# A change to a kernel

A Trainium2 kernel in Tile for eight cores. Each change is traced through the code before it is run; then its result is given, and at the end why.

## The inputs

From the reference program:

~~~python
kernel_name = 'mk_flamingo_gated_d1_seqx_r8_caec54'
~~~

The reference program's inputs, by name, type and shape, before any split over the cores:

~~~text
x: bfloat16 [4, 256, 256]
ctx_1024: bfloat16 [4, 256, 128]
fside_BxSx2_0: bfloat16 [4, 256, 2]
g_xattn: bfloat16 [1]
g_ffn: bfloat16 [1]
L0_xattn_Wq: bfloat16 [256, 256]
L0_xattn_Wkv: bfloat16 [128, 512]
L0_xattn_Wout: bfloat16 [256, 256]
L0_xattn_bout: bfloat16 [256]
L0_ffn_router_weight: bfloat16 [64, 256]
L0_ffn_gate_up_proj: bfloat16 [64, 256, 192]
L0_ffn_down_proj: bfloat16 [64, 96, 256]
~~~

## The kernel

This version passes the check below.

~~~python
import numpy as np
from contextlib import ExitStack
import concourse.bass as bass
import concourse.tile as tile
from concourse import mybir
BF16 = mybir.dt.bfloat16
F16 = mybir.dt.float16
F32 = mybir.dt.float32
ALU = mybir.AluOpType
ACTF = mybir.ActivationFunctionType
PSUM = bass.MemoryType.PSUM
N_CORES = 8
CS = (slice(0, 192), slice(192, 256))
GROUPS = [list(range(N_CORES))]
E, I, D = 64, 96, 256
CAP = 128.0
SHIFT = -5.0
TWO_PI = float(2 * np.pi) * (1 - 2e-7)
MAGIC = 12582912.0
def input_shard_spec():
    return {
        "x": (("core_a", "core_b"), "hbm", None),
        "ctx_1024": (("core_a", "core_b"), None, None),
        "fside_BxSx2_0": (("core_a", "core_b"), None, None),
    }
def _consts():
    upper = np.triu(np.ones((128, 128), np.float16), 1)
    hmask = ((np.arange(128)[:, None] // 8) % 4 == np.arange(4)[None, :]).astype(np.float16)
    p, c = np.arange(128)[:, None], np.arange(8)[None, :]
    after = ((p > c) & (p < 8)).astype(np.float16)
    own = (p == c).astype(np.float16)
    return np.concatenate([upper, np.repeat(hmask, 128, axis=1), after, own], axis=1)
def kernel(tc: tile.TileContext, ins: dict, outs: list) -> None:
    nc = tc.nc
    out = outs[0]
    x, ctx, pos = ins["x"], ins["ctx_1024"], ins["fside_BxSx2_0"]
    wq, wkv = ins["L0_xattn_Wq"], ins["L0_xattn_Wkv"]
    wout, bout = ins["L0_xattn_Wout"], ins["L0_xattn_bout"]
    rw, gu, dn = ins["L0_ffn_router_weight"], ins["L0_ffn_gate_up_proj"], ins["L0_ffn_down_proj"]
    V, A, G = nc.vector, nc.scalar, nc.gpsimd
    with ExitStack() as st:
        st.enter_context(tc.manual_schedule(engines={mybir.EngineType.Activation, mybir.EngineType.DVE, mybir.EngineType.PE}))
        cp = st.enter_context(tc.tile_pool(name="const", bufs=1))
        wk = st.enter_context(tc.tile_pool(name="work", bufs=1))
        pt = st.enter_context(tc.tile_pool(name="ps_t", bufs=2, space=PSUM))
        po = st.enter_context(tc.tile_pool(name="ps_o", bufs=1, space=PSUM))
        pos_sb = cp.tile([128, 2, 2], BF16, name="pos_sb")
        nc.sync.dma_start(out=pos_sb[:], in_=pos[0, :, :].rearrange("(k p) c -> p k c", p=128))
        x_sb = cp.tile([128, D], BF16, name="x_sb")
        nc.sync.dma_start(out=x_sb[:], in_=x[0, :, :])
        ctx_sb = cp.tile([128, 2, 128], BF16, name="ctx_sb")
        nc.sync.dma_start(out=ctx_sb[:], in_=ctx[0, :, :].rearrange("(k p) c -> p k c", p=128))
        wkv_sb = cp.tile([128, 512], BF16, name="wkv_sb")
        nc.sync.dma_start(out=wkv_sb[:], in_=wkv[:, :])
        wq_sb = cp.tile([128, 2, D], BF16, name="wq_sb")
        nc.sync.dma_start(out=wq_sb[:], in_=wq[:, :].rearrange("(p j) c -> p j c", j=2))
        cst = cp.tile([128, 656], F16, name="cst")
        cdram = nc.inline_tensor(_consts(), name="kconst")
        nc.sync.dma_start(out=cst[:], in_=cdram[:, :])
        gts = cp.tile([128, 2], BF16, name="gts")
        nc.sync.dma_start(out=gts[:, 0:1], in_=ins["g_xattn"][:].unsqueeze(0).to_broadcast([128, 1]))
        nc.sync.dma_start(out=gts[:, 1:2], in_=ins["g_ffn"][:].unsqueeze(0).to_broadcast([128, 1]))
        wo_sb = cp.tile([128, 2, D], BF16, name="wo_sb")
        rw_sb = cp.tile([64, D], BF16, name="rw_sb")
        bo_sb = cp.tile([1, D], BF16, name="bo_sb")
        nc.sync.dma_start(out=wo_sb[:], in_=wout[:, :].rearrange("(j p) c -> p j c", p=128))
        nc.sync.dma_start(out=rw_sb[:], in_=rw[:, :])
        nc.sync.dma_start(out=bo_sb[:], in_=bout[:].unsqueeze(0))
        gu_sb, dn_sb = [], []
        for c in range(16):
            es = slice(4 * c, 4 * c + 4)
            g_ = cp.tile([128, 4, 2, 192], BF16, name=f"gu{c}")
            nc.sync.dma_start(out=g_[:], in_=gu[es, :, :].rearrange("e (p j) f -> p e j f", j=2))
            gu_sb.append(g_)
        dnv = dn[:, :, :].rearrange("e i h -> (e i) h").rearrange("(b p) h -> p b h", p=128)
        held = []
        for c in range(24):
            d_ = cp.tile([128, 2, D], BF16, name=f"dn{c}")
            ld = nc.sync.dma_start(out=d_[:], in_=dnv[:, 2 * c:2 * c + 2, :])
            dn_sb.append(d_)
            held.append(ld)
        upper = cst[:, 0:128]
        hm_full = cst[:, 128:640].rearrange("p (h q) -> p h q", h=4)
        A.preload_act_table_set("silu_and_others")
        zt = cp.tile([128, 256], BF16, name="zt")
        V.memset(zt[:], 0.0)
        QB = cp.tile([128, 2, 16, 128], F16, name="QB")
        V.memset(QB[:, 0], 0.0)
        V.memset(QB[:, 1, 0:11], 0.0)
        pid_v = nc.snap(nc.vector.partition_id())
        idb = cp.tile([128, 128], BF16, name="idb")
        G.memset(idb[:], 1.0)
        G.affine_select(out=idb[:], in_=idb[:], pattern=[[-1, 128]], compare_op=ALU.is_equal, fill=0.0, base=0, channel_multiplier=1)
        idh = cp.tile([128, 128], F16, name="idh")
        G.tensor_copy(idh[:], idb[:])
        ident = idh[:]
        oneb = cp.tile([1, 128], BF16, name="oneb")
        G.memset(oneb[:], 1.0)
        tiny = cp.tile([1, 16, 9], BF16, name="tiny")
        G.memset(tiny[:], 0.0)
        G.memset(tiny[:, :, 8:9], 1e-20)
        vaug = cp.tile([128, 2, 32, 9], F16, name="vaug")
        G.memset(vaug[:], 1.0)
        ones = cp.tile([128, 128], F16, name="ones")
        G.memset(ones[:], 1.0)
        G.memset(QB[:, 1, 11:16], 0.0)
        ps = ExitStack()
        pbig = ps.enter_context(tc.tile_pool(name="ps_s", bufs=2, space=PSUM))
        wz = pbig.tile([128, 224], F32, name="wz", tag="s")
        def warm(n, wz=wz):
            for _ in range(n):
                nc.tensor.matmul(wz[:], lhsT=zt[:, 0:128], rhs=zt[:, 0:224], start=True, stop=True)
        warm(16)
        ang = wk.tile([128, 2, 2, 2, 2, 2], F32, name="ang")
        pb = pos_sb[:].unsqueeze(3).to_broadcast([128, 2, 2, 2])
        for h_, fr in ((0, 1.0), (1, 0.01)):
            V.tensor_scalar(ang[:, :, 0, :, h_], pb, fr / (2 * np.pi), 0.0, ALU.mult, ALU.add)
            V.tensor_scalar(ang[:, :, 1, :, h_], pb, fr / (2 * np.pi), 0.25, ALU.mult, ALU.add)
        angf = ang[:].rearrange("a b c d e f -> a (b c d e f)")
        kk = wk.tile([128, 32], F32, name="kk")
        V.tensor_scalar(kk[:], angf, MAGIC, MAGIC, ALU.add, ALU.subtract)
        V.tensor_tensor(kk[:], angf, kk[:], ALU.subtract)
        sc = wk.tile([128, 2, 2, 8], F16, name="sc")
        A.activation(sc[:].rearrange("a b c d -> a (b c d)"), kk[:], ACTF.Sin, scale=TWO_PI)
        A.preload_act_table_set("natural_log_exp_and_others")
        def rstd(mv, nm):
            rs = wk.tile([128, 1], F32, name=f"rs_{nm}")
            lv = wk.tile([128, 1], F32, name=f"lv_{nm}")
            A.activation(lv[:], mv[:, 1:2], ACTF.Ln, bias=1e-5)
            A.activation(rs[:], lv[:], ACTF.Exp, scale=-0.5)
            return rs
        wkr = cp.tile([128, D], BF16, name="wkr")
        wk5 = wkv_sb[:, 0:D].rearrange("p (c r) -> p c r", r=2)
        wkr5 = wkr[:].rearrange("p (c r) -> p c r", r=2)
        G.tensor_scalar(wkr5[:, :, 0], wk5[:, :, 1], -1.0, 0.0, ALU.mult, ALU.add)
        G.tensor_copy(wkr5[:, :, 1], wk5[:, :, 0])
        wqr = cp.tile([128, 2, D], BF16, name="wqr")
        wq5 = wq_sb[:].rearrange("p j (c r) -> p (j c) r", r=2)
        wqr5 = wqr[:].rearrange("p j (c r) -> p (j c) r", r=2)
        G.tensor_scalar(wqr5[:, :, 0], wq5[:, :, 1], -1.0, 0.0, ALU.mult, ALU.add)
        G.tensor_copy(wqr5[:, :, 1], wq5[:, :, 0])
        st1 = wk.tile([128, 6], F32, name="st1")
        V.bn_stats(st1[:], x_sb[:])
        scx = wk.tile([128, 3, 2, 16, 8], F16, name="scx")
        V.tensor_copy(
            scx[:, 0:2].rearrange("p t s h d -> p (t s) h d"),
            sc[:].rearrange("p t s d -> p (t s) d").unsqueeze(2).to_broadcast([128, 4, 16, 8]))
        mv1 = wk.tile([128, 2], F32, name="mv1")
        V.bn_aggr(mv1[:], st1[:])
        xc = wk.tile([128, D], F16, name="xc")
        V.tensor_scalar(xc[:], x_sb[:], mv1[:, 0:1], None, ALU.subtract)
        rs1 = rstd(mv1, "1")
        pu = ps.enter_context(tc.tile_pool(name="ps_u", bufs=1, space=PSUM))
        cT_ps = pt.tile([128, 2, 128], BF16, name="cT_ps", tag="t")
        for k in range(2):
            nc.tensor.transpose(cT_ps[:, k, :], ctx_sb[:, k, :], idb[:])
        rp = cp.tile([128, 3, 2, 128], F16, name="rp")
        rpk_ps = pu.tile([128, 2, 2, 128], F16, name="rpk_ps", tag="u")
        for t in range(2):
            for s in range(2):
                nc.tensor.transpose(rpk_ps[:, t, s, :], scx[:, t, s].rearrange("p h d -> p (h d)"), ident)
        cT = cp.tile([128, 256], BF16, name="cT")
        V.tensor_copy(cT[:], cT_ps[:].rearrange("p k c -> p (k c)"))
        xT_ps = pt.tile([128, 2, 128], F16, name="xT_ps", tag="t")
        xcv = xc[:].rearrange("t (p j) -> t p j", j=2)
        for j in range(2):
            nc.tensor.transpose(xT_ps[:, j, :], xcv[:, :, j], ident)
        V.tensor_copy(rp[:, 0:2], rpk_ps[:])
        xT = wk.tile([128, 2, 128], F16, name="xT")
        V.tensor_copy(xT[:], xT_ps[:])
        scf = sc[:].rearrange("p t s d -> p t (s d)")
        V.tensor_scalar(scx[:, 2], scf[:, bass.ds(pid_v % 2, 1), :].rearrange("p t (s d) -> p (t s) d", d=8).unsqueeze(2).to_broadcast([128, 2, 16, 8]), rs1[:], None, ALU.mult)
        warm(0)
        kT = cp.tile([128, 2, 2, 128], F16, name="kT")
        qT = wk.tile([128, 2, 128], F16, name="qT")
        def k_mm(m):
            kps = pt.tile([128, 2, 2, 128], F32, name="kps", tag="t")
            for r_, w_ in ((0, wkr), (1, wkv_sb)):
                nc.tensor.matmul(kps[:, r_].rearrange("p t q -> p (t q)"), lhsT=w_[:, m * 128:(m + 1) * 128], rhs=cT[:], start=True, stop=True)
            return kps
        def k_mul(kps):
            kab = wk.tile([128, 2, 2, 128], F32, name="kab", tag="kab", bufs=2)
            V.tensor_tensor(kab[:], kps[:], rp[:, 0:2].rearrange("p t s q -> p s t q"), ALU.mult)
            return kab
        def k_add(m, kab, eng=V):
            eng.tensor_tensor(kT[:, m], kab[:, 0], kab[:, 1], ALU.add)
        def q_mul(qps):
            qab = wk.tile([128, 2, 128], F32, name="qab", tag="qab", bufs=2)
            V.tensor_tensor(qab[:], qps[:], rp[:, 2], ALU.mult)
            return qab
        def q_add(m, qab):
            V.tensor_tensor(qT[:, m], qab[:, 0], qab[:, 1], ALU.add)
        def q_mm(m):
            qps = pt.tile([128, 2, 128], F32, name="qps", tag="t")
            for r_, w_ in ((0, wqr), (1, wq_sb)):
                for j in range(2):
                    nc.tensor.matmul(qps[:, r_, :], lhsT=w_[:, j, m * 128:(m + 1) * 128], rhs=xT[:, j, :], start=(j == 0), stop=(j == 1))
            return qps
        def q_block(m, g, h0=0, h1=4):
            gs = slice(32 * g, 32 * g + 32)
            V.tensor_tensor(QB[gs, m, 4 * g + h0:4 * g + h1, :], qT[gs, m:m + 1, :].to_broadcast([32, h1 - h0, 128]), hm_full[gs, h0:h1], ALU.mult)
        kps = k_mm(0)
        vps = pu.tile([128, 2, 256], F32, name="vps", tag="u")
        for k in range(2):
            nc.tensor.matmul(vps[:, k, :], lhsT=cT[:, k * 128:(k + 1) * 128], rhs=wkv_sb[:, 256:512], start=True, stop=True)
        rpq_ps = pbig.tile([128, 2, 128], F16, name="rpq_ps", tag="s")
        for s in range(2):
            nc.tensor.transpose(rpq_ps[:, s, :], scx[:, 2, s].rearrange("p h d -> p (h d)"), ident)
        A.copy(rp[:, 2], rpq_ps[:])
        for k in range(2):
            A.copy(vaug[:, k, :, 0:8], vps[:, k, :].rearrange("p (h d) -> p h d", d=8))
        eg = wk.tile([128, 2], F32, name="eg")
        A.activation(eg[:], gts[:], ACTF.Exp, scale=2.0)
        qps = q_mm(0)
        warm(2)
        k_add(0, k_mul(kps), G)
        kps = k_mm(1)
        q_add(0, q_mul(qps))
        warm(1)
        qps = q_mm(1)
        wc = wk.tile([128, 2, D + 1], F32, name="wc")
        bc = wk.tile([1, D + 1], F32, name="bc")
        whl = cp.tile([128, 2, 2, D + 1], F16, name="whl")
        bhl = cp.tile([1, 2, D + 1], F16, name="bhl")
        junk = wk.tile([128, D], BF16, name="junk")
        for j in range(2):
            A.activation(junk[:], wo_sb[:, j, :], ACTF.Copy, scale=1.0 / D, accum_out=wc[:, j, D:D + 1])
        A.activation(junk[0:1], bo_sb[:], ACTF.Copy, scale=1.0 / D, accum_out=bc[:, D:D + 1])
        for j in range(2):
            G.tensor_scalar(wc[:, j, 0:D], wo_sb[:, j, :], wc[:, j, D:D + 1], 0.0, ALU.subtract, ALU.add)
        G.tensor_scalar(bc[:, 0:D], bo_sb[:], bc[:, D:D + 1], 0.0, ALU.subtract, ALU.add)
        for src, hi, lo in ((wc[:], whl[:, 0], whl[:, 1]), (bc[:], bhl[:, 0], bhl[:, 1])):
            G.tensor_copy(hi, src)
            G.tensor_tensor(lo, src, hi, ALU.subtract)
        xc32 = cp.tile([128, D], F32, name="xc32")
        G.tensor_scalar(xc32[:], x_sb[:], mv1[:, 0:1], 0.0, ALU.subtract, ALU.add)
        for h_ in (0, 2):
            q_block(0, 0, h_, h_ + 2)
        own = cp.tile([8, 128], F16, name="own")
        after = cp.tile([8, 1], F32, name="after")
        rT = cp.tile([128, 2, 64], BF16, name="rT")
        tg = cp.tile([128, 2], F32, name="tg")
        flag = cp.tile([1, 1], mybir.dt.int32, name="flag")
        def run(safe, ps, pbig, pu):
            ops = [pu.tile([128, 16, 9], F32, name="ops0", tag="u")]
            oat = lambda h: (ops[0], h) if h < 16 else (ops[1], h - 16) if h < 24 else (ops[2], h - 24)
            SCALE = float(1.0 / np.sqrt(np.float32(8)))
            rec = wk.tile([128, 32, 1], F32, name="rec")
            a32 = wk.tile([128, 32, 8], F32, name="a32")
            ahl = wk.tile([128, 2, 32, 8], F16, name="ahl")
            aT0 = wk.tile([128, 2, 128], F16, name="aT0")
            aT1 = [wk.tile([128, 128], F16, name=f"aT1{i_}") for i_ in range(2)]
            aT = [[aT0[:, 0, :], aT0[:, 1, :]], [aT1[0][:], aT1[1][:]]]
            def scores_fast(n):
                m, g = divmod(n, 4)
                sps = pbig.tile([128, 2, 512], F32, name="sps", tag="s")
                w = 2 if n == 0 else 4
                for h_ in range(0, 4, w):
                    for kt in range(2):
                        nc.tensor.matmul(sps[:, kt, 128 * h_:128 * (h_ + w)], lhsT=kT[:, m, kt, :], rhs=QB[:, m, 4 * g + h_:4 * g + h_ + w].rearrange("p h q -> p (h q)"), start=True, stop=True)
                pT = wk.tile([128, 2, 4, 128], F16, name="pT", tag="pT", bufs=3)
                A.activation(pT[:].rearrange("p k h q -> p k (h q)"), sps[:], ACTF.Exp, scale=SCALE, bias=SHIFT, saturate=True)
                return pT
            scores = scores_fast
            def scores_safe(n):
                m, g = divmod(n, 4)
                sps = pbig.tile([128, 2, 512], F32, name="sps", tag="s")
                for kt in range(2):
                    nc.tensor.matmul(sps[:, kt, :], lhsT=kT[:, m, kt, :], rhs=QB[:, m, 4 * g:4 * g + 4].rearrange("p h q -> p (h q)"), start=True, stop=True)
                ss = wk.tile([128, 2, 512], F32, name="ss")
                V.tensor_copy(ss[:], sps[:])
                mx = wk.tile([128, 1, 512], F32, name="mx")
                V.tensor_tensor(mx[:, 0], ss[:, 0], ss[:, 1], ALU.max)
                G.partition_all_reduce(mx[:, 0], mx[:, 0], 128, bass.bass_isa.ReduceOp.max)
                V.tensor_tensor(ss[:], ss[:], mx[:].to_broadcast([128, 2, 512]), ALU.subtract)
                pT = wk.tile([128, 2, 4, 128], F16, name="pT", tag="pT", bufs=3)
                A.activation(pT[:].rearrange("p k h q -> p k (h q)"), ss[:], ACTF.Exp, scale=SCALE)
                return pT
            if safe:
                A.preload_act_table_set("natural_log_exp_and_others")
                scores = scores_safe
            def pv(n, pT):
                if n in (0, 4, 6):
                    o_, nh = oat(4 * n)[0], (16, 8, 8)[(0, 4, 6).index(n)]
                    nc.tensor.matmul(o_[:].rearrange("p h d -> p (h d)"), lhsT=oneb[:], rhs=tiny[:, 0:nh].rearrange("p h d -> p (h d)"), start=True, stop=False)
                for h in range(4):
                    for kt in range(2):
                        nc.tensor.matmul(oat(4 * n + h)[0][:, oat(4 * n + h)[1], :], lhsT=pT[:, kt, h, :], rhs=vaug[:, kt, 4 * n + h, :], start=False, stop=(n in (3, 5, 7) and h == 3 and kt == 1))
            def norm(h0, h1):
                hm, n = slice(h0, h1), h1 - h0
                o_ = oat(h0)[0][:, oat(h0)[1]:oat(h0)[1] + n, :]
                V.reciprocal(rec[:, hm], o_[:, :, 8:9])
                V.tensor_tensor(ahl[:, 0, hm], o_[:, :, 0:8], rec[:, hm].to_broadcast([128, n, 8]), ALU.mult)
                V.tensor_tensor(a32[:, hm], o_[:, :, 0:8], rec[:, hm].to_broadcast([128, n, 8]), ALU.mult)
                V.tensor_tensor(ahl[:, 1, hm], a32[:, hm], ahl[:, 0, hm], ALU.subtract)
            def attn_T(m, lohi, cp_, dst):
                hm = slice(16 * m, 16 * m + 16)
                aT_ps = pt.tile([128, len(lohi), 128], F16, name="aT_ps", tag="t")
                for k, i_ in enumerate(lohi):
                    nc.tensor.transpose(aT_ps[:, k, :], ahl[:, i_, hm].rearrange("t h d -> t (h d)"), ident)
                cp_(dst.rearrange("p (k t) -> p k t", t=128), aT_ps[:])
            def attn_out(m, i_):
                for w_ in range(2 - i_):
                    nc.tensor.matmul(xo_ps[:], lhsT=aT[m][i_], rhs=whl[:, w_, m, :], start=(m == i_ == w_ == 0), stop=(m == 1 and i_ == 1))
            pTs = [scores(0)]
            if not safe:
                q_block(0, 1)
            pTs.append(scores(1))
            if not safe:
                kab = k_mul(kps)
                q_block(0, 2)
                qab = q_mul(qps)
                q_block(0, 3)
                k_add(1, kab)
                q_add(1, qab)
                for g in range(4):
                    q_block(1, g)
                V.tensor_copy(own[:], cst[0:8, bass.ds(pid_v + 648, 1)].to_broadcast([8, 128]))
                V.tensor_copy(after[:], cst[0:8, bass.ds(pid_v + 640, 1)])
            ops.append(po.tile([128, 8, 9], F32, name="ops1", tag="o"))
            for n in range(8):
                if n + 2 < 8:
                    pTs.append(scores(n + 2))
                if n == 5:
                    attn_T(0, (0, 1), V.tensor_copy, aT0[:].rearrange("p k t -> p (k t)"))
                if n == 7:
                    wz2 = pbig.tile([128, 224], F32, name="wz2", tag="s")
                    warm(4, wz2)
                pv(n, pTs[n])
                if n == 2 and not safe:
                    rT_ps = pt.tile([128, 2, 64], BF16, name="rT_ps", tag="t")
                    rwv = rw_sb[:].rearrange("e (p j) -> e p j", j=2)
                    for j in range(2):
                        nc.tensor.transpose(rT_ps[:, j, :], rwv[:, :, j], idb[0:64, 0:64])
                    V.tensor_copy(rT[:], rT_ps[:])
                if n == 3:
                    norm(0, 16)
                    if not safe:
                        V.tensor_scalar(eg[:], eg[:], 1.0, None, ALU.add)
                        V.reciprocal(eg[:], eg[:])
                        V.tensor_scalar(tg[:], eg[:], -2.0, 1.0, ALU.mult, ALU.add)
                if n == 5:
                    norm(16, 24)
                    ops.append(pu.tile([128, 8, 9], F32, name="ops2", tag="u"))
            xo_ps = po.tile([128, D + 1], F32, name="xo_ps", tag="o")
            attn_out(0, 0)
            norm(24, 32)
            for i_ in range(2):
                nc.tensor.matmul(xo_ps[:], lhsT=ones[0:1, :], rhs=bhl[:, i_, :], start=False, stop=False)
            attn_T(1, (0,), A.copy, aT[1][0])
            attn_out(0, 1)
            warm(1, wz2)
            attn_T(1, (1,), V.tensor_copy, aT[1][1])
            attn_out(1, 0)
            attn_out(1, 1)
            warm(5, wz2)
            xh = wk.tile([128, D], F16, name="xh")
            for j in range(2):
                V.scalar_tensor_tensor(xh[:, j::2], xo_ps[:, j:D:2], tg[:, 0:1], xc32[:, j::2], ALU.mult, ALU.add)
            sq = wk.tile([128, D], BF16, name="sq")
            ssq, lv2, rs2 = (wk.tile([128, 1], F32, name=n_) for n_ in ("ssq", "lv2", "rs2"))
            A.activation(sq[:], xh[:], ACTF.Square, accum_out=ssq[:])
            A.activation(lv2[:], ssq[:], ACTF.Ln, scale=1.0 / D, bias=1e-5)
            A.activation(rs2[:], lv2[:], ACTF.Exp, scale=-0.5)
            A.preload_act_table_set("silu_and_others")
            xhT, xlT = ([cp.tile([128, 128], F16, name=f"{n_}{j}") for j in range(2)] for n_ in ("xhT", "xlT"))
            def tr(src, dst):
                sv = src[:].rearrange("t (p j) -> t p j", j=2)
                t_ps = [pt.tile([128, 128], F16, name="t_ps", tag="t") for _ in range(2)]
                for j in range(2):
                    nc.tensor.transpose(t_ps[j][:], sv[:, :, j], ident)
                for j in range(2):
                    V.tensor_copy(dst[j][:], t_ps[j][:])
            tr(xh, xhT)
            x1c = cp.tile([128, D], F32, name="x1c")
            V.scalar_tensor_tensor(x1c[:], xo_ps[:, 0:D], tg[:, 0:1], xc32[:], ALU.mult, ALU.add)
            mn2 = wk.tile([128, 1], F32, name="mn2")
            V.scalar_tensor_tensor(mn2[:], xo_ps[:, D:D + 1], tg[:, 0:1], mv1[:, 0:1], ALU.mult, ALU.add)
            maskx = wk.tile([128, E + 32], F16, name="maskx")
            bad = wk.tile([128, 2, 32], F16, name="bad")
            G.tensor_scalar(bad[:, 0], rec[:, :, 0], 16.0, 0.0, ALU.is_gt, ALU.add)
            G.tensor_scalar(bad[:, 1], rec[:, :, 0], 1.0 / 60000.0, 0.0, ALU.is_lt, ALU.add)
            G.tensor_tensor(maskx[:, E:E + 32], bad[:, 0], bad[:, 1], ALU.add)
            mask = maskx[:, 0:E]
            xl = wk.tile([128, D], F16, name="xl")
            V.tensor_tensor(xl[:], x1c[:], xh[:], ALU.subtract)
            ps.close()
            pgs = ExitStack()
            pg = pgs.enter_context(tc.tile_pool(name="ps_g", bufs=5, space=PSUM))
            hu, hT = [], []
            def gate_up(c):
                gp = po.tile([128, 2, 192], F32, name="gp5", tag="o") if c == 5 else pg.tile([128, 2, 192], F32, name="gp", tag="g")
                for j in range(2):
                    nc.tensor.matmul(gp[:], lhsT=xhT[j][:], rhs=gu_sb[c // 2][:, 2 * (c % 2):2 * (c % 2) + 2, j, :], start=(j == 0), stop=(j == 1))
                sg = wk.tile([128, 2, 96], F16, name="sg", tag="sg", bufs=4)
                A.activation(sg[:], gp[:, :, 0:96], ACTF.Silu, scale=rs2[:])
                if c % 2 == 0:
                    hu.append(wk.tile([128, 4, 96], F16, name=f"hu{c // 2}"))
                return gp, sg
            def glu(c, gs_):
                gp, sg = gs_
                V.tensor_tensor(hu[c // 2][:, 2 * (c % 2):2 * (c % 2) + 2, :], gp[:, :, 96:192], sg[:], ALU.mult)
            hws = {}
            def gate(k):
                h_ = wk.tile([128, 4, 96], F16, name="hw", tag="hw", bufs=8)
                eng = G if k % 2 and k < 15 else V
                eng.tensor_tensor(h_[:], hu[k][:], wg[:, 4 * k:4 * k + 4].unsqueeze(2).to_broadcast([128, 4, 96]), ALU.mult)
                hws[k] = h_
            def turn(k):
                t_ps = pt.tile([128, 3, 128], F16, name="hT_ps", tag="t")
                hf_ = hws.pop(k)[:].rearrange("p e f -> p (e f)")
                for b in range(3):
                    nc.tensor.transpose(t_ps[:, b, :], hf_[:, 128 * b:128 * b + 128], ident)
                o_ = wk.tile([128, 3, 128], F16, name=f"hT{k}")
                A.copy(o_[:], t_ps[:])
                hT.append(o_)
            ys = [po.tile([128, 192], F32, name="y0_ps", tag="o")]
            def down(k, hf):
                cs = CS[hf]
                for b in range(3):
                    t = 3 * k + b
                    nc.tensor.matmul(ys[hf][:], lhsT=hT[k][:, b, :], rhs=dn_sb[t // 2][:, t % 2, cs], start=(t == 0), stop=(t == 47))
            q = [gate_up(0), gate_up(1), gate_up(2)]
            tr(xl, xlT)
            q.append(gate_up(3))
            lg_ps = pt.tile([128, E], F32, name="lg_ps", tag="t")
            i_ = 0
            for t_ in (xhT, xlT):
                for j in range(2):
                    nc.tensor.matmul(lg_ps[:], lhsT=t_[j][:], rhs=rT[:, j, :], start=(i_ == 0), stop=(i_ == 3))
                    i_ += 1
            q.append(gate_up(4))
            lg = wk.tile([128, E], F32, name="lg")
            glu(0, q[0])
            V.tensor_copy(lg[:], lg_ps[:])
            top = wk.tile([128, 8], F32, name="top")
            glu(1, q[1])
            V.max(top[:], lg[:])
            glu(2, q[2])
            rep = wk.tile([128, E], F32, name="rep")
            V.match_replace(rep[:], top[:], lg[:], -3.0e38)
            glu(3, q[3])
            V.tensor_tensor(mask, rep[:], lg[:], ALU.not_equal)
            glu(4, q[4])
            LAG = 20
            ng = 0
            wg = wk.tile([128, E], F16, name="wg")
            hrs, nmx, den, rden = (wk.tile([128, 1], F32, name=n_) for n_ in ("hrs", "nmx", "den", "rden"))
            th, th1, ex, w1 = (wk.tile([128, E], F32, name=n_) for n_ in ("th", "th1", "ex", "w1"))
            for c in range(5, 32):
                g_ = gate_up(c)
                if c == 8:
                    cn_ps = pt.tile([8, E + 32], F32, name="cn_ps", tag="t")
                    nc.tensor.matmul(cn_ps[:], lhsT=ones[:, 0:8], rhs=maskx[:], start=True, stop=True)
                    mine = wk.tile([8, E + 32], F16, name="mine")
                    V.tensor_scalar(mine[:, 0:E], cn_ps[:, 0:E], after[:], None, ALU.mult)
                    i_ = V.tensor_copy(mine[:, E:E + 32], cn_ps[:, E:E + 32])
                    if not safe:
                        for ld in held:
                            tc.add_manual_dep(ld.ins, i_.ins.name, mybir.DependencyInfo(mybir.DependencyClass.Sync, mybir.DependencyReason.DATA), reason="counts first")
                    every = wk.tile([8, 8, E + 32], F16, name="every")
                    with tc.collective(replica_groups=GROUPS, shared_outs=[every[:]], sems=1) as cc:
                        (recv,) = cc.sems
                        cc.remote_dma_broadcast_einops(every[:], mine[:], remote_sem=recv, repeat="R p f -> S p R f")
                        cc.wait_inc(recv, 16, acquire=[every[:]])
                    esum = wk.tile([8, 4, E + 32], F16, name="esum")
                    G.tensor_tensor(esum[:], every[:, 0:4], every[:, 4:8], ALU.add)
                    for w in (2, 1):
                        G.tensor_tensor(esum[:, 0:w], esum[:, 0:w], esum[:, w:2 * w], ALU.add)
                if c < 31:
                    glu(c, g_)
                else:
                    for e in range(2):
                        V.scalar_tensor_tensor(h15[:, 2 + e], g_[0][:, e, 96:192], wl[:, e:e + 1], g_[1][:, e], ALU.mult, ALU.mult)
                if c == 5:
                    G.tensor_scalar(hrs[:], rs2[:], 0.5, 0.0, ALU.mult, ALU.add)
                if c == 6:
                    G.tensor_scalar(nmx[:], top[:, 0:1], hrs[:], -1.0, ALU.mult, ALU.mult)
                if c == 7:
                    A.activation(th[:], lg[:], ACTF.Tanh, bias=nmx[:], scale=hrs[:])
                if c == 8:
                    G.tensor_scalar(th1[:], th[:], -1.0, 1.0, ALU.mult, ALU.add)
                if c == 9:
                    V.reciprocal(th1[:], th1[:])
                if c == 10:
                    V.scalar_tensor_tensor(th1[:], th[:], 1.0, th1[:], ALU.add, ALU.mult)
                if c == 11:
                    V.scalar_tensor_tensor(ex[:], th1[:], 1.0, mask, ALU.mult, ALU.mult, accum_out=den[:])
                if c == 12:
                    V.reciprocal(rden[:], den[:])
                if c == 13:
                    G.tensor_scalar(w1[:], ex[:], rden[:], rs2[:], ALU.mult, ALU.mult)
                if c == 18:
                    pos_ps = pt.tile([128, E], F32, name="pos_ps", tag="t")
                    nc.tensor.matmul(pos_ps[:], lhsT=upper, rhs=mask, start=True, stop=False)
                    nc.tensor.matmul(pos_ps[:], lhsT=own[:], rhs=esum[:, 0, 0:E], start=False, stop=True)
                    V.scalar_tensor_tensor(wg[:], pos_ps[:], CAP, w1[:], ALU.is_lt, ALU.mult)
                if c == 22:
                    wl = wk.tile([128, 2], F32, name="wl")
                    V.tensor_copy(wl[:], wg[:, 62:64])
                if c == 30:
                    h15 = wk.tile([128, 4, 96], F16, name="h15")
                    G.tensor_tensor(h15[:, 0:2], hu[15][:, 0:2], wg[:, 60:62].unsqueeze(2).to_broadcast([128, 2, 96]), ALU.mult)
                    hws[15] = h15
                if c == 24:
                    x1 = cp.tile([128, D], F32, name="x1")
                    G.tensor_scalar(x1[:], x1c[:], mn2[:], 0.0, ALU.add, ALU.add)
                if c == 25 and not safe:
                    fsum = wk.tile([1, 1], F32, name="fsum")
                    V.tensor_reduce(fsum[:], esum[0:1, 0, E:E + 32], mybir.AxisListType.X, ALU.add)
                    V.tensor_copy(flag[:], fsum[:])
                for _ in range(2):
                    if c >= 18 and 2 * ng + 1 <= c and ng <= c - 13 and ng < 15:
                        gate(ng)
                        ng += 1
                if c >= LAG:
                    turn(c - LAG)
                if c >= LAG + 2:
                    down(c - LAG - 2, 0)
            ys.append(pg.tile([128, 64], F32, name="y1_ps", tag="g"))
            turn(12)
            down(10, 0)
            turn(13)
            down(11, 0)
            turn(14)
            down(12, 0)
            turn(15)
            down(13, 0)
            down(14, 0)
            down(15, 0)
            for k in range(16):
                down(k, 1)
            allo = cp.tile([128, 8, D], BF16, name="allo")
            ov = out[:, :, :].rearrange("b s d -> (b s) d").rearrange("(r p) d -> p r d", p=128)
            with tc.collective(replica_groups=GROUPS, shared_outs=[allo[:]], sems=1) as cc:
                (recv,) = cc.sems
                inc = 0
                for hf in range(2):
                    cs = CS[hf]
                    om = wk.tile([128, CS[hf].stop - CS[hf].start], BF16, name=f"om{hf}")
                    V.scalar_tensor_tensor(om[:], ys[hf][:], tg[:, 1:2], x1[:, cs], ALU.mult, ALU.add)
                    inc += cc.remote_dma_broadcast_einops(allo[:, :, cs], om[:], remote_sem=recv, repeat="R p f -> S p R f")
                cc.wait_inc(recv, inc, acquire=[allo[:]])
            nc.sync.dma_start(out=ov[:, :, :], in_=allo[:])
            pgs.close()
        run(False, ps, pbig, pu)
        redo = nc.values_load(flag[:], min_val=0, max_val=65536, skip_runtime_bounds_check_because="a count of at most 8 x 32 x 128 rows")
        with tc.If(redo != 0, preferred_fallthrough_block=False):
            ps = ExitStack()
            pbig = ps.enter_context(tc.tile_pool(name="ps_s2", bufs=2, space=PSUM))
            pu = ps.enter_context(tc.tile_pool(name="ps_u2", bufs=1, space=PSUM))
            run(True, ps, pbig, pu)
~~~

## The check

Each version is built for the chip and then run in the instruction-level simulator with its race detector on. The run must end, and the outputs must be finite and agree with the reference within bounds. A version can fail by a data race, a semaphore race, a deadlock, NaN or inf, wrong values, a read of memory that it has not written, or a refusal by the build. The simulator fills memory that was never written with NaN and refuses most reads of bytes that still belong to an earlier tile. Tile gives a tile its slot at its first write; tiles of one tag take their slots in the order in which the code first writes them, while other ready work may be reordered; a deadlock over slots is found when the kernel is built.

## Change 1, to the kernel above

~~~diff
--- before.py
+++ after.py
@@ -402,7 +402,7 @@
                 V.tensor_tensor(hu[c // 2][:, 2 * (c % 2):2 * (c % 2) + 2, :], gp[:, :, 96:192], sg[:], ALU.mult)
             hws = {}
             def gate(k):
-                h_ = wk.tile([128, 4, 96], F16, name="hw", tag="hw", bufs=8)
+                h_ = wk.tile([128, 4, 96], F16, name="hw", tag="hw", bufs=12)
                 eng = G if k % 2 and k < 15 else V
                 eng.tensor_tensor(h_[:], hu[k][:], wg[:, 4 * k:4 * k + 4].unsqueeze(2).to_broadcast([128, 4, 96]), ALU.mult)
                 hws[k] = h_
@@ -442,12 +442,17 @@
             glu(3, q[3])
             V.tensor_tensor(mask, rep[:], lg[:], ALU.not_equal)
             glu(4, q[4])
-            LAG = 20
+            LAG = 23
             ng = 0
             wg = wk.tile([128, E], F16, name="wg")
             hrs, nmx, den, rden = (wk.tile([128, 1], F32, name=n_) for n_ in ("hrs", "nmx", "den", "rden"))
             th, th1, ex, w1 = (wk.tile([128, E], F32, name=n_) for n_ in ("th", "th1", "ex", "w1"))
             for c in range(5, 32):
+                if c == 20:
+                    pos_ps = pt.tile([128, E], F32, name="pos_ps", tag="t")
+                    nc.tensor.matmul(pos_ps[:], lhsT=upper, rhs=mask, start=True, stop=False)
+                    nc.tensor.matmul(pos_ps[:], lhsT=own[:], rhs=esum[:, 0, 0:E], start=False, stop=True)
+                    V.scalar_tensor_tensor(wg[:], pos_ps[:], CAP, w1[:], ALU.is_lt, ALU.mult)
                 g_ = gate_up(c)
                 if c == 8:
                     cn_ps = pt.tile([8, E + 32], F32, name="cn_ps", tag="t")
@@ -490,11 +495,6 @@
                     V.reciprocal(rden[:], den[:])
                 if c == 13:
                     G.tensor_scalar(w1[:], ex[:], rden[:], rs2[:], ALU.mult, ALU.mult)
-                if c == 18:
-                    pos_ps = pt.tile([128, E], F32, name="pos_ps", tag="t")
-                    nc.tensor.matmul(pos_ps[:], lhsT=upper, rhs=mask, start=True, stop=False)
-                    nc.tensor.matmul(pos_ps[:], lhsT=own[:], rhs=esum[:, 0, 0:E], start=False, stop=True)
-                    V.scalar_tensor_tensor(wg[:], pos_ps[:], CAP, w1[:], ALU.is_lt, ALU.mult)
                 if c == 22:
                     wl = wk.tile([128, 2], F32, name="wl")
                     V.tensor_copy(wl[:], wg[:, 62:64])
@@ -510,7 +510,7 @@
                     V.tensor_reduce(fsum[:], esum[0:1, 0, E:E + 32], mybir.AxisListType.X, ALU.add)
                     V.tensor_copy(flag[:], fsum[:])
                 for _ in range(2):
-                    if c >= 18 and 2 * ng + 1 <= c and ng <= c - 13 and ng < 15:
+                    if c >= 20 and 2 * ng + 1 <= c and ng <= c - 13 and ng < 15:
                         gate(ng)
                         ng += 1
                 if c >= LAG:
@@ -518,14 +518,9 @@
                 if c >= LAG + 2:
                     down(c - LAG - 2, 0)
             ys.append(pg.tile([128, 64], F32, name="y1_ps", tag="g"))
-            turn(12)
-            down(10, 0)
-            turn(13)
-            down(11, 0)
-            turn(14)
-            down(12, 0)
-            turn(15)
-            down(13, 0)
+            for k in range(32 - LAG, 16):
+                turn(k)
+                down(k - 2, 0)
             down(14, 0)
             down(15, 0)
             for k in range(16):
~~~

### Trace

1. The hunks, in order.
- `gate`: tag `hw` goes from `bufs=8` to `bufs=12`; each slot is [128, 4, 96] F16.
- `LAG = 20` becomes 23. The block that writes `pos_ps` (pool `pt`, tag `t`, 2 slots) and `wg` is added at the head of the trip `c == 20`, ahead of `gate_up(20)`.
- The same block is removed from `c == 18`, where it stood after `gate_up` and `glu`.
- The gate condition goes from `c >= 18` to `c >= 20`.
- The tail's four written-out `turn`/`down` pairs become `for k in range(32 - LAG, 16): turn(k); down(k - 2, 0)`.

2. Space for `hw`. One slot is 4*96*2 = 768 bytes per partition, so four more cost 3072 bytes. The large items are `gu` 16*3072 = 49152, `dn` 24*1024 = 24576, `hu` and `hT` 12288 each, `hw` 12*768 = 9216, `QB` 8192, `pT` 6144, `ss` 4096, `allo` 4096, `kab` 4096, `every` and `esum` about 2.3 KiB, and about twenty tiles of 1 to 2 KiB beside smaller ones. That stands well below the roughly 208 KiB usable. PSUM pools are untouched: `pg` 5, `pt` 2, `po` 1, eight banks. Closed.

3. Gate trips by hand, with `2 * ng + 1 <= c`, `ng <= c - 13`, `ng < 15`, at most two per trip.
- c=20: 0, 1. c=21: 2, 3. c=22: 4, 5. c=23: 6, 7. c=24: 8, 9. c=25: 10, 11.
- c=26: 12 (25 <= 26); 13 fails (27 > 26). c=27: 13. c=28: 14 fails (29 > 28). c=29: 14. c=30 and 31: none.

All of 0..14 are gated, and 15 comes from `h15` at c=30 and 31. Is every `hu[k]` whole when read? `gate(12)` at c=26 needs glu(24) and glu(25), both earlier in the code; `gate(14)` at c=29 needs glu(29), which precedes the gates in that trip. Tile tracks the read after write. Closed.

4. Slots of `hw`. `turn(c - 23)` runs at the end of trips 23..31, giving k = 0..8. Does any gate need a slot whose release stands later on an ordered queue?
- Before `turn(0)` at c=23, gates 0..7 are live: 8.
- At c=24, gates 8 and 9 are written before `turn(1)`: 1..9 live, 9.
- At c=25: 2..11, 10 live.
- At c=26: `gate(12)` is the thirteenth tile and reuses the slot of gate 0, whose transposes were issued at c=23. Live 3..12, 10.
- At c=27: `gate(13)` reuses slot 1, freed by `turn(1)` at c=24. At c=29: `gate(14)` reuses slot 2, freed at c=25.

Every release lies in an earlier trip, so V cannot block on a transpose that waits for V's later work. Odd gates go to G, and each waits only for `wg`, `hu` and such a slot. No cycle of slots here.

5. The moved `pos_ps` block: operands. `mask` is written at the V `not_equal` before the loop. `own` is written in the first run, outside `if safe`, and is kept for the second. `esum` is finished by the G adds written at c=8. `w1` comes from G at c=13. All precede c=20. Both matmuls are F16 operands into one F32 PSUM tile of 256 bytes, with `start=True` on the first and `stop=True` on the second. The STT on V has one PSUM input, `pos_ps`, and SBUF `w1`, so the PSUM page's limit of one tensor input from PSUM for VectorE in the Trainium skill is kept. Legal.

6. Who reads `wg` first? `gate(0)` is now at c=20, after the STT in the same trip. `wl` copies `wg[:, 62:64]` at c=22. `h15` reads `wg[:, 60:62]` at c=30. No reader remains at 18 or 19, because the gate condition moved with the block. No read of unwritten bytes.

7. Tag `t` order. Tiles before: two `t_ps` for `xl`, then `lg_ps`, `cn_ps`, then `pos_ps`, then `hT_ps` from c=23. `pos_ps` takes the slot of `lg_ps`, released by the V copy and long past; the first `hT_ps` takes that of `cn_ps`, released by the two V reads at c=8. The second `hT_ps` needs the STT on V at c=20. Later ones need only the `A.copy` of a `turn` two back. Nothing writes `t` between 20 and 23. Closed.

8. Can PE waiting for `esum` ahead of `gate_up(20)` close a loop? `esum` needs the collective started at c=8, whose source `mine` needs V work at c=8 and the `cn_ps` matmul. None of that needs PE from trip 20. On V, the STT stands after glu(19) and before glu(20); glu(19) needs `gate_up(19)`, already issued before the new matmuls. On A, Silu(20) waits for `gate_up(20)`, which waits behind the pos matmuls and for a `gp` slot released by a glu several trips back. Every edge goes backward in the code. The peers' counts likewise depend only on their trips up to 8. No deadlock.

9. `turn` and `down` trips. In the loop: `turn` 0..8 and, from c=25, `down(c - 25, 0)` gives 0..6. The tail's range is 9..15: turn(9), down(7), turn(10), down(8), up to turn(15), down(13), then the kept `down(14, 0)` and `down(15, 0)`. Each k appears once, in order, so `hT.append` keeps index k. `start=(t == 0)` falls at c=25 and `stop=(t == 47)` at down(15). `hws.pop(9..14)` finds tiles gated by c=29, and `hws[15]` is set at c=30, with its second half written at c=31 before the tail. Sums keep their order.

10. Bank of `y0_ps`. `po` tag `o` has one slot. `gp5` is written at c=5 and read by Silu and glu(5); `y0_ps` is first written by `down(0, 0)`, now at c=25, still after. `y1_ps` in tag `g` is first written after `down(15, 0)`, when the glus and the two h15 STTs have been issued. PE writing `y0_ps` shares its bank with no live tile. The PSUM page of the Trainium skill calls for guarding by bank, and Tile serializes engines within a tensor. Closed.

11. Flag and held loads. `fsum` at c=25 reads `esum`, unaffected. The `dn` loads still depend on the `mine` copy at c=8, and the first `down` is at c=25. The second run under `tc.If` traces the same code with fresh names; `flag` is written only in the first. The collectives and their waits carry no edited line.

12. Weighing. The change delays one block by two trips and the transposes by three, with enough slots and a tail that covers every index once. The riskiest new access is the reuse of `hw` slots by `gate(12)` to `gate(14)`; it is closed by `bufs=12` with `turn(0)` to `turn(2)` issued in earlier trips. The next is PE's wait for `esum` before `gate_up(20)`, closed by every producer lying in earlier trips. No fault was found; the forecast is that the version passes.

Verdict before the run: it passes the check (chance of passing: 95 in 100).

### Result

The version passed the check.

## Why change 1 passed

A near version read memory that it had not written, or went out of bounds:

~~~text
concourse.bass_interp.WorkerFailure: Worker process crashed during simulation: 1 (exit code 1), 2 (exit code 1), 3 (exit code 1), 4 (exit code 1), 5 (exit code 1), 6 (exit code 1), 7 (exit code 1), 8 (exit code 1)
Worker 1 raised RuntimeError: Attempt to read data for sbuf tensor hu13_867 (id: 197) accessed memory that's partially uninitialized
(The other workers' errors are in this exception's `raised`, and on stderr.)
~~~

From that version to this one:

~~~diff
--- before.py
+++ after.py
@@ -473,8 +473,4 @@
                     for w in (2, 1):
                         G.tensor_tensor(esum[:, 0:w], esum[:, 0:w], esum[:, w:2 * w], ALU.add)
-                for _ in range(2):
-                    if c >= 20 and 2 * ng + 1 <= c and ng <= c - 13 and ng < 15:
-                        gate(ng)
-                        ng += 1
                 if c < 31:
                     glu(c, g_)
@@ -514,4 +510,8 @@
                     V.tensor_reduce(fsum[:], esum[0:1, 0, E:E + 32], mybir.AxisListType.X, ALU.add)
                     V.tensor_copy(flag[:], fsum[:])
+                for _ in range(2):
+                    if c >= 20 and 2 * ng + 1 <= c and ng <= c - 13 and ng < 15:
+                        gate(ng)
+                        ng += 1
                 if c >= LAG:
                     turn(c - LAG)
~~~

The tightest place is the gate loop against `glu`. `gate(k)` reads all four experts of `hu[k]`; `glu(2k)` writes the first two and `glu(2k+1)` the last two. `2 * ng + 1 <= c` admits equality, so a gate may run in the very trip whose `glu(c, g_)` completes its input. Gates 0 to 12 have slack (`gate(12)` runs at c=26, after `glu(25)`). `gate(13)` at c=27 and `gate(14)` at c=29 have none. They are right only because the loop `for _ in range(2):` stands after `glu(c, g_)` in the trip.

The near version put that loop before `glu(c, g_)`. There `gate(13)` at c=27 read `hu[13]` when only `glu(26)` had written it, and the message names exactly that tile: `hu13_867`, "partially uninitialized". `gate(14)` would have met the same fault at c=29 (not run).

The deciding rule comes from the code and the message: Tile derives dependences from the order in which the code writes accesses, so a read placed ahead of its writer gets no wait for it.

The other risks close too. `gate(12)` to `gate(14)` reuse `hw` slots freed by `turn(0)` to `turn(2)` at c=23 to 25, and the tail's `range(32 - LAG, 16)` covers 9 to 15 once each.

On a chip. No chip run of this version is shown, and a pass in the simulator leaves that open.

The trace in hindsight. The forecast was right. Step 3 decided it: it ran the gate schedule trip by trip and noted that `gate(14)` at c=29 needs glu(29), "which precedes the gates in that trip". That is the line order the near version broke; `gate(13)` at c=27 rests on it in the same way, though step 3 listed it without testing it. Step 12 ranked `hw` slot reuse as the riskiest access, while the near version's run points at the equality case of step 3. The pass settles the slot, PSUM-tag and `esum` doubts of steps 4, 7 and 8 for the simulator.

To carry over. When a software-pipelined consumer is moved or its trip condition edited, list the trips where the condition holds with equality and check that the producer's line stands before the consumer's within that same trip.
